# A change to a kernel

A Trainium2 kernel in raw Bass. Each change is traced through the code before it is run; then its result is given, and at the end why.

## The inputs

From the reference program:

~~~python
kernel_name = 'mk_seq_postln_d1_jaxref_r8_65ff3b'
~~~

The reference program's inputs, by name, type and shape:

~~~text
L0_attn_hidden_states: float32 [2, 1024, 128]
L0_attn_Wq: float32 [128, 128]
L0_attn_bq: float32 [128]
L0_attn_Wk: float32 [128, 128]
L0_attn_bk: float32 [128]
L0_attn_Wv: float32 [128, 128]
L0_attn_bv: float32 [128]
L0_ffn_ln1_g: float32 [128]
L0_ffn_ln1_b: float32 [128]
L0_ffn_ln2_g: float32 [128]
L0_ffn_ln2_b: float32 [128]
L0_ffn_wq: float32 [128, 128]
L0_ffn_bq: float32 [128]
L0_ffn_wk: float32 [128, 128]
L0_ffn_bk: float32 [128]
L0_ffn_wv: float32 [128, 128]
L0_ffn_bv: float32 [128]
L0_ffn_wo: float32 [128, 128]
L0_ffn_bo: float32 [128]
L0_ffn_gate_w: float32 [128, 8]
L0_ffn_gate_b: float32 [8]
L0_ffn_w1: float32 [8, 128, 512]
L0_ffn_b1: float32 [8, 512]
L0_ffn_w2: float32 [8, 512, 128]
L0_ffn_b2: float32 [8, 128]
~~~

## The kernel

This version passes the check below. Parts that the changes do not touch are left out, as marked.

~~~python
from contextlib import ExitStack
from itertools import zip_longest
import numpy as np
import concourse.bass as bass
from concourse import mybir
ALU = mybir.AluOpType
ACT = mybir.ActivationFunctionType
AX_X = mybir.AxisListType.X
F32 = mybir.dt.float32
I32 = mybir.dt.int32
BF16 = mybir.dt.bfloat16
P = 128
B, SEQ, HS = 2, 1024, 128
H, D = 16, 8
BLK = 64
TT = SEQ // P
G = B * TT
E, F = 8, 512
# ... lines 19 to 34 stand in the diff
ROOT_STEPS = 3
NQ = 4
ROWS6 = 6 * D
ROWS9 = ROWS6 + 3
NSLOT = 6
Q_HI, Q_MID, Q_LO = (0, 1, 2), (3, 4), (5,)
K_HI, K_MID, K_LO = (0, 3, 5), (1, 4), (2,)
NR, NE = 2, 3
RING = 8
ALL, LOW, UPP = (0, P), (0, BLK), (BLK, P)
# ... lines 45 to 83 left out
        L.max_acts.append(dict(tiles=(j, j + 1), n=320, mms=[m for i in (0, 1) for m in turns(
            lambda off: window(j + i, off, 512 * i))]))
    L.max_acts.append(dict(tiles=(TT - 1,), n=256, mms=turns(lambda off: window(TT - 1, off, 0))))
# ... lines 87 to 94 left out
    first = [dict(n=512, mms=[(ALL, i * P, (t * P, P), (0, 1, 0, P)) for i, t in enumerate(range(4 * s, 4 * s + 4))])
             for s in range(2)]
# ... lines 97 to 133 left out
    first, final = {}, {}
# ... lines 135 to 148 left out
NORM_STEPS = [("RES", 0, 0), ("RES", 1, 1)] + [("SUM", (0, i), 2 + i) for i in range(TT // 2)] + [("ROOT", 0, 6)] + \
    [("SCALE", (0, i), 9 + i) for i in range(TT // 2)]
NORM_LATE = [("SCALE", (1, i), 2 * i) for i in range(TT // 2)] + [("FBO", 0, 9), ("FBO", 1, 11)]
# ... lines 152 to 158 stand in the diff
def between(steps, li, b, t0, pace=1.0):
    return [(t0 + pace * t, 9, kind, li, b, k) for kind, k, t in steps]
def plan(layers):
# ... lines 162 to 170 left out
    acts, exp_at, exp_end, i = [], [], [], 0
    for v in range(2 * UNITS):
        li, u = divmod(v, UNITS)
# ... lines 174 to 181 left out
        first = min(j for j, at in enumerate(beats) if at >= half + LEAD - 0.5)
# ... lines 183 to 185 left out
        for j, steps in enumerate(L.exp_acts):
# ... lines 187 to 200 left out
        li, u = divmod(v, UNITS)
# ... lines 202 to 209 left out
    acts += between(QKV_STEPS, 1, 1, exp_end[UNITS - 1] + 46, 2.4)
    acts += between(NORM_LATE, 1, 1, exp_end[UNITS - 1] + 130, 2)
# ... lines 212 to 223 stand in the diff
        kind, li, u, k = key
# ... lines 225 to 227 left out
        elif kind in BY_DVE or key[:3] == ("PJQ", 0, 0):
            dve[key] = len(dve)
        elif kind in BY_ACT:
            act[key] = len(act)
    return dve, act
def build(nc, x, Wq, bq, Wk, bk, Wv, bv, ln1_g, ln1_b, ln2_g, ln2_b, fwq, fbq, fwk, fbk, fwv, fbv, fwo, fbo,
          gate_w, gate_b, w1, b1, w2, b2, out):
    LAYERS = [mark_ends(block_layer()), mark_ends(full_layer())]
    ACTS = plan(LAYERS)
    DRING, ARING = ring_tables(ACTS, LAYERS)
    with ExitStack() as ctx:
        def sb(name, shape, dt=F32):
            return ctx.enter_context(nc.sbuf_tensor(name, shape, dt))
        def pb(name, shape, dt=F32):
            return ctx.enter_context(nc.psum_tensor(name, shape, dt))
        def sem(name):
            return ctx.enter_context(nc.semaphore(name))
        X = sb("X", [P, G, HS])
        X1 = sb("X1", [P, G, HS])
        CTX = sb("CTX", [P, TT, B, H * D])
        XT = sb("XT", [P, G * P])
        HN2 = sb("HN2", [P, G, ROW])
        VST = sb("VST", [P, TT, B, H * D])
        QS = sb("QS", [P, B, NSLOT, 2, SEQ], BF16)
        QKT = sb("QKT", [P, NQ, 2, SEQ], BF16)
        TQ = [sb(f"TQ{i}", [P, 512]) for i in range(4)]
# ... lines 254 to 258 left out
        WO = sb("WO", [P, GATED])
# ... lines 260 to 264 left out
        GC2 = sb("GC2", [P, 3])
# ... lines 266 to 270 left out
        B2S = sb("B2S", [3, E * HS], BF16)
        B1C = sb("B1C", [P, E * FC])
        PIDX = sb("PIDX", [P, 1])
        RATIO = sb("RATIO", [P, TT])
        IDF = sb("IDF", [P, P])
# ... lines 276 to 281 left out
        MT = [sb(f"MT{i}", [6 * TT, P], BF16) for i in range(2)]
        OS = sb("OS", [P, 512])
        RS = sb("RS", [P, 32])
        ST = sb("ST", [P, G, 6])
        MV = sb("MV", [P, G, 2])
        VE = sb("VE", [P, G])
        SD = sb("SD", [P, G])
        RD = sb("RD", [P, G])
# ... lines 290 to 293 left out
        LM = sb("LM", [P, TT])
# ... lines 295 to 348 stand in the diff
        s_wt = sem("s_wt"); s_wready = sem("s_wready"); s_bscaled = sem("s_bscaled")
        s_dfill = sem("s_dfill"); s_dread = sem("s_dread"); s_afill = sem("s_afill"); s_aread = sem("s_aread")
# ... lines 351 to 354 left out
        s_av = sem("s_av"); s_oe = sem("s_oe"); s_rs = sem("s_rs")
        s_dve = sem("s_dve")
        s_var = sem("s_var"); s_stat = sem("s_stat"); s_norm = sem("s_norm")
# ... lines 358 to 372 stand in the diff
        LAST_MAX = [(len(L.max_acts) - 1, 1) for L in LAYERS]
        LAST_EXP = [(len(L.exp_steps) - 1, 0) for L in LAYERS]
        def before(per, v):
            return per[0] * min(v, UNITS) + per[1] * max(v - UNITS, 0)
# ... lines 377 to 383 left out
        def wait(eng, s, value):
            if value > 0:
                eng.wait_ge(s, value)
        def wait_out(eng, key):
            if key in DRING:
                eng.wait_ge(s_dread, DRING[key] + 1)
            else:
                eng.wait_ge(s_aread, ARING[key] + 1)
        def wait_filled(eng, key):
            if key in DRING:
                eng.wait_ge(s_dfill, DRING[key] + 1)
            else:
                eng.wait_ge(s_afill, ARING[key] + 1)
        def bank(key):
            return RB[DRING[key] % NR] if key in DRING else EX[ARING[key] % NE]
# ... lines 399 to 418 left out
        def _(sp):
# ... lines 420 to 440 left out
            for i, v in enumerate((ln2_g, ln2_b, fbo)):
                sp.dma_start(GC2[:, i:i + 1], v.unsqueeze(1)).then_inc(s_small, 16)
            for i, v in enumerate((ln1_g, ln1_b)):
# ... lines 444 to 455 stand in the diff
                    b = u // PAIRS
# ... lines 457 to 468 left out
                    for h, head in enumerate(heads_of(u)):
                        sp.dma_start(QKT[64 * h:64 * h + ROWS6, v % NQ, :, :].rearrange("r w t -> r (w t)"),
                                     QS[head * D:(head + 1) * D, b, :, :, :].rearrange("d s w t -> d (s w t)")
# ... lines 472 to 480 stand in the diff
                if kind == "MT":
                    wait_out(sp, (kind, li, u, k))
                    i, n = rows_of(v, k)[0], TT // (1 + li)
                    for h in range(2):
# ... lines 485 to 492 stand in the diff
                        sp.dma_start(B2S[i:i + 1, :], B2P[i][:]).then_inc(s_b2s, 16)
            for act_ in ACTS:
# ... lines 495 to 514 stand in the diff
            nc.gpsimd.memset(IDB[:], 0.0).then_inc(s_rank, 1)
# ... lines 516 to 538 left out
            for e in range(1, E):
                nc.gpsimd.memset(LESS[:, e, 0:e], float(P)).then_inc(s_less, 1)
# ... lines 541 to 550 stand in the diff
                    w, half = k
# ... lines 552 to 620 left out
                if kind == "SUMS":
                    pool.wait_ge(s_woe, 2 * u + k + 1)
                    g0 = u * TT + 4 * k
                    nc.gpsimd.tensor_tensor(HN2[:, g0:g0 + 4, HS:2 * HS], X[:, g0:g0 + 4, :], X1[:, g0:g0 + 4, :],
                                            ALU.add).then_inc(s_sums, 1)
                if kind == "SCAT":
# ... lines 627 to 637 stand in the diff
                        ins = nc.gpsimd.tensor_tensor(B2R[:].rearrange("p (e n) -> p e n", e=E),
# ... lines 639 to 642 left out
                    elif k == 2:
                        ins = nc.gpsimd.tensor_tensor(B2R[:], B2R[:], B2P[0][:], ALU.subtract)
                    elif k == 3:
                        ins = nc.gpsimd.tensor_copy(B2P[1][:], B2R[:])
                    else:
                        ins = nc.gpsimd.tensor_tensor(B2P[2][:], B2R[:], B2P[1][:], ALU.subtract)
# ... lines 649 to 663 left out
                if kind == "MS":
# ... lines 665 to 676 left out
                    nc.gpsimd.tensor_tensor(m[:, :, 2, :], r, m[:, :, 1, :], ALU.subtract).then_inc(s_split, 1)
            for act_ in ACTS:
# ... lines 679 to 690 stand in the diff
            nc.scalar.mul(WQKV[:, 0:HS], EX[2][:, 0:HS], SCALE).then_inc(s_wready, 1)
            nc.scalar.copy(WQKV[:, HS:3 * HS], EX[2][:, HS:3 * HS]).then_inc(s_wready, 1)
            scaled = [False]
            def do(kind, li, u, k):
# ... lines 695 to 728 left out
                if kind == "EXP":
                    j, h = k
                    for e in LAYERS[li].exp_acts[j]:
                        n = LAYERS[li].exp_steps[e]["n"]
                        at = before(NX, v) + e
                        if at >= RING:
                            old = at - RING
                            ov = old // NX[0] if old < UNITS * NX[0] else UNITS + (old - UNITS * NX[0]) // NX[1]
                            act.wait_ge(s_av, before(NAV, ov) + av_group_of(ov // UNITS, old - before(NX, ov)) + 1)
# ... lines 738 to 743 stand in the diff
                    (i, used), n = rows_of(v, k), 6 * TT // (1 + li)
                    wait(act, s_mrow[i], 32 * used)
                    nc.scalar.copy(MT[i][0:n, :], ps[:].bitcast(BF16)[0:n, 0:P]).then_inc(s_aread, 1)
                if kind == "SCALE" and (li, u) == (2, 1):
                    act.wait_ge(s_stat, 1)
                    for t in (2 * k[1], 2 * k[1] + 1):
                        g = u * TT + t
                        nc.scalar.activation(HN2[:, g, 0:HS], X[:, g, :], ACT.Identity, bias=NMR[:, t:t + 1],
                                             scale=RD[:, t:t + 1]).then_inc(s_norm, 1)
# ... lines 753 to 759 left out
                do(*act_)
# ... lines 761 to 784 stand in the diff
        def _(dve):
            chain = [0]
            def link(ins):
                chain[0] += 1
                ins.then_inc(s_dve, 1)
                dve.wait_ge(s_dve, chain[0])
            def step(ins):
                chain[0] += 1
                ins.then_inc(s_dve, 1)
# ... lines 794 to 799 left out
            def root_guess(v, y, t):
                link(nc.vector.tensor_scalar(t.bitcast(I32), v.bitcast(I32), 1, None, ALU.logical_shift_right))
                return nc.vector.tensor_scalar(y.bitcast(I32), t.bitcast(I32), -1.0, float(0x5f3759df), ALU.mult, ALU.add)
            def root(v, y, t):
                for _ in range(ROOT_STEPS):
                    link(nc.vector.scalar_tensor_tensor(t, y, -0.5, y, ALU.mult, ALU.mult))
                    link(nc.vector.tensor_tensor(t, t, v, ALU.mult))
                    link(nc.vector.scalar_tensor_tensor(y, t, 1.5, y, ALU.add, ALU.mult))
            def tiles_of(count, tl, s):
                link(nc.vector.tensor_tensor(CMP8[:], count.unsqueeze(2).broadcast_to([P, E, TT]),
                                             KC[:, 0:TT].unsqueeze(1).broadcast_to([P, E, TT]), ALU.is_gt))
                link(nc.vector.tensor_reduce(tl, CMP8[:], AX_X, ALU.add))
                link(nc.vector.tensor_tensor(CMP8[:], tl.unsqueeze(1).broadcast_to([P, E, E]), LESS[:], ALU.mult))
                link(nc.vector.tensor_reduce(s, CMP8[:], AX_X, ALU.add))
            def per_tile(x):
                return x.unsqueeze(1).broadcast_to([P, TT, E])
            def do(kind, li, u, k):
# ... lines 817 to 903 left out
                if kind == "ARG":
                    rank = per_tile(RANK[:])
# ... lines 906 to 912 stand in the diff
                    link(nc.vector.tensor_tensor(LG[:], LG[:], per_tile(GB[:]), ALU.add))
                    link(nc.vector.tensor_reduce(LM[:], LG[:], AX_X, ALU.max))
# ... lines 915 to 919 left out
                if kind == "CNT":
                    ps = bank((kind, li, u, k))
                    past = ps[:, 0:TT * E].rearrange("p (t e) -> p t e", e=E)
# ... lines 923 to 951 stand in the diff
                    if k == (0, 0):
# ... lines 953 to 959 left out
                if kind == "OT":
# ... lines 961 to 969 left out
                    nc.vector.tensor_tensor(CTX[:, :, b, 4 * p * D:4 * (p + 1) * D].rearrange("p t (r d) -> p t r d", d=D),
                                            cells[:, :, 0:D].rearrange("p (t r) d -> p t r d", r=4),
                                            RS[:].rearrange("p (t r) -> p t r", r=4).unsqueeze(3).broadcast_to([P, TT, 4, D]),
# ... lines 973 to 1022 stand in the diff
            pe.wait_ge(s_w, 16 * 3)
            for i in range(3):
                pe.transpose(EX[2][:, i * P:(i + 1) * P], WRAW[:, i, :], IDF[:]).then_inc(s_wt, 1)
            def claim(key):
                if key in DRING:
                    wait(pe, s_dread, DRING[key] - NR + 1)
                else:
                    wait(pe, s_aread, ARING[key] - NE + 1)
# ... lines 1031 to 1036 stand in the diff
                if n == 1:
                    return line[:, c0:c0 + width]
# ... lines 1039 to 1043 left out
            def do(kind, li, u, k):
# ... lines 1045 to 1113 left out
                if kind == "CNT":
# ... lines 1115 to 1117 left out
                    pe.matmul(ps[:, 0:n], TRI[:], oh, start=True, stop=False, skip_group_check=True)
                    for t in range(1, TT + 1):
# ... lines 1120 to 1125 stand in the diff
                    if k == 0:
# ... lines 1127 to 1188 left out
            for i, act_ in enumerate(ACTS):
# ... lines 1190 to 1195 left out
                else:
# ... lines 1197 to 1243 stand in the diff
_NAMES = ['L0_attn_' + n for n in _INS] + ['L0_ffn_' + n for n in _FFN]
def kernel(**inputs):
# ... lines 1246 to 1251 left out
    for name in _NAMES:
        a = _np.ascontiguousarray(inputs[name])
        arrays[f"in_{name}_dram"] = a
        args.append(nc.dram_tensor(f"in_{name}_dram", a.shape, _mybir.dt.from_np(a.dtype), kind="ExternalInput").ap())
# ... lines 1256 to 1259 left out
~~~

## The check

Each version is built for the chip and then run in the instruction-level simulator with its race detector on. The run must end, and the outputs must be finite and agree with the reference within bounds. A version can fail by a data race, a semaphore race, a deadlock, NaN or inf, wrong values, a read of memory that it has not written, or a refusal by the build. The simulator fills memory that was never written with NaN and refuses most reads of bytes that still belong to an earlier tile.

## Change 1, to the kernel above

~~~diff
--- before.py
+++ after.py
@@ -19,16 +19,16 @@
 FC = F // P
 PAIRS = H // 2
 UNITS = B * PAIRS
-SLOTS = G + E - 1
+SB = TT + E - 1
+SLOTS = B * SB
 ROW = 2 * HS + 1
 GATED = HS + E
-NHT, NYB, NYT = 4, 3, 12
-STAGED = 13
-CHUNKS = [(i, min(i + 4, SLOTS)) for i in range(0, SLOTS, 4)]
-SUM_CHUNKS = [(i, min(i + 8, SLOTS)) for i in range(0, SLOTS, 8)]
-NORM_GROUPS = [(0, 4), (4, 8), (8, 12), (12, 16), (16, 20), (20, 22), (22, 23)]
-W2_AT = F
-WEXP = F + FC * HS
+NHT, NTB, NYB = 4, 3, 4
+CHUNKS = [(i, min(i + 4, SB)) for i in range(0, SB, 4)]
+SUM_CHUNKS = [(0, 8), (8, SB)]
+NORM_GROUPS = ([(0, 4), (4, 8), (8, 12), (12, SB)], [(0, 4), (4, 8), (8, 11), (11, 13), (13, SB)])
+NW0, NW1 = 6, 8
+ROUTED = 4
 FAR = 4096
 SCALE = float(np.float32(1.0 / np.sqrt(D)))
 EPS = 1e-5
@@ -152,7 +152,20 @@
 POST_STEPS = [("CT", 0, 0), ("CT", 1, 2), ("WO", 0, 4), ("WO", 1, 6)] + \
     [("SUM", (0, i), 8 + i) for i in range(TT // 2)] + [("ROOT", 0, 12)] + \
     [("SCALE", (0, i), 17 + i) for i in range(TT // 2)] + [("SUMS", 0, 15), ("SUMS", 1, 16)]
-ROUTE_STEPS = [("ARG", 0, 0), ("CNT", 0, 4), ("SCAT", 0, 6)]
+ROUTE_STEPS = [("ARG", 0, 0), ("CNT", 0, 4), ("SCAT", 0, 6), ("EJ", 0, 7)]
+def last_steps():
+    steps = [("XG", 0, 0), ("CT", 1, 0), ("CT", 1, 1), ("UP", 0, 0), ("WO", 1, 0), ("WO", 1, 1)]
+    steps += [("SUM", 1, (0, i)) for i in range(TT // 2)] + [("ROOT", 1, 0), ("SUMS", 1, 0), ("SUMS", 1, 1)]
+    for n in range(1, SB + 1):
+        if n < SB:
+            if n % 4 == 0:
+                steps.append(("XG", 0, n // 4))
+            steps.append(("UP", 0, n))
+        if n == ROUTED:
+            steps += [("ARG", 1, 0)] + [("SCALE", 1, (0, i)) for i in range(TT // 2)] + \
+                [("CNT", 1, 0), ("SCAT", 1, 0), ("EJ", 1, 0)]
+        steps.append(("DN", 0, n - 1))
+    return steps
 UNIT_LEN = (9.0, 19.2)
 LEAD = 7.0
 START = 17.0
@@ -212,12 +225,11 @@
     acts += between(POST_STEPS, 2, 0, exp_end[UNITS + PAIRS - 1] + 4, 1.5)
     acts += between(ROUTE_STEPS, 2, 0, max_at[2 * UNITS] + 1.5)
     acts += [(max_at[UNITS + 2] + 10 + 4 * i, 9, "B2", 2, 0, i) for i in range(6)]
-    acts += between(POST_STEPS, 2, 1, exp_end[2 * UNITS - 1] + 100, 1)
-    acts += between(ROUTE_STEPS, 2, 1, exp_end[2 * UNITS - 1] + 130, 1)
+    acts += [(exp_end[2 * UNITS - 1] + 100 + i, 9, kind, 2, u, k) for i, (kind, u, k) in enumerate(last_steps())]
     acts.sort(key=lambda a: a[:2])
     return [a[2:] for a in acts]
 BY_DVE = ("MAX", "OT", "PJV", "WO", "FOLD", "CNT")
-BY_ACT = ("MT", "XT", "CT", "PJQ")
+BY_ACT = ("MT", "XT", "CT", "PJQ", "XG", "UP", "DN")
 def ring_tables(acts, layers):
     dve, act = {}, {}
     for key in acts:
@@ -295,54 +307,47 @@
         OH = sb("OH", [P, TT + 1, E], BF16)
         RANK = sb("RANK", [P, E])
         PREF = sb("PREF", [P, TT, E])
-        PAST = sb("PAST", [P, TT, E])
         CMP8 = sb("CMP8", [P, E, E])
         LESS = sb("LESS", [P, E, E])
         TL = [sb(f"TL{i}", [P, E]) for i in range(B)]
         S128 = [sb(f"S128{i}", [P, E]) for i in range(B)]
-        HOLE = sb("HOLE", [P, E])
-        FILL = sb("FILL", [P, E])
-        FRESH = sb("FRESH", [P, E])
-        OVER = sb("OVER", [P, E])
-        ENDS = sb("ENDS", [P, 2 * E])
+        ENDS = sb("ENDS", [P, E])
         POSF = sb("POSF", [P, G])
         POS = sb("POS", [P, G], mybir.dt.uint32)
-        EJF = sb("EJF", [P, SLOTS])
-        EJT = sb("EJT", [P, SLOTS])
+        EJF = sb("EJF", [P, SB])
         EJ = sb("EJ", [P, SLOTS], mybir.dt.int32)
         B1S = sb("B1S", [P, SLOTS, FC])
-        JC = sb("JC", [P, SLOTS])
+        JC = sb("JC", [P, G])
         KC = sb("KC", [P, G])
         TRI = sb("TRI", [P, P], BF16)
         ONESB = sb("ONESB", [P, P], BF16)
         ONES = sb("ONES", [P, P])
         ZERO = sb("ZERO", [P, ROW])
-        free = QS[:].rearrange("p b s w t -> p (b s w t)").bitcast(F32)
-        WA = free[:, 0:E * WEXP].rearrange("p (e w) -> p e w", e=E)
-        RSB = free[:, E * WEXP:E * WEXP + SLOTS * (HS + 1)].rearrange("p (s n) -> p s n", n=HS + 1)
-        XSB = QKT[:].rearrange("p i w t -> p (i w t)").bitcast(F32)[:, 0:SLOTS * HS].rearrange("p (s n) -> p s n", n=HS)
+        split = [QS[:, i].rearrange("p s w t -> p (s w t)").bitcast(F32) for i in range(B)]
         work = PR[:].rearrange("p a h q -> p (a h q)")
-        XST = work[:, 0:SLOTS * P]
-        o = SLOTS * P
-        HT = [work[:, o + i * F:o + (i + 1) * F] for i in range(NHT)]
-        o += NHT * F
-        YT = [work[:, o + i * HS:o + (i + 1) * HS] for i in range(NYT)]
-        o += NYT * HS
-        CMP = work[:, o:o + SLOTS * 2 * E].rearrange("p (s e) -> p s e", e=2 * E)
-        o += SLOTS * 2 * E
-        OHJ = work[:, o:o + SLOTS * E].rearrange("p (s e) -> p s e", e=E)
-        o += SLOTS * E
-        B1X = work[:, o:o + SLOTS * FC * E].rearrange("p (s c e) -> p s c e", c=FC, e=E)
-        homes = [VST[:].rearrange("p t b c -> p (t b c)"), CTX[:].rearrange("p t b c -> p (t b c)"), XT[:],
-                 X1[:].rearrange("p g c -> p (g c)"), X[:].rearrange("p g c -> p (g c)")]
-        W1S = ([t[:] for t in TQ] + [w[:, i * F:(i + 1) * F] for w in homes for i in range(4)])[:SLOTS]
+        units = QKT[:].rearrange("p i w t -> p (i w t)").bitcast(F32)
+        n_sorted, n_sums = SB * HS, SB * (HS + 1)
+        WA = split[0][:, 0:E * F].rearrange("p (e w) -> p e w", e=E)
+        W1S = [[split[0][:, (E + i) * F:(E + i + 1) * F] for i in range(4)] + [TQ[2][:], TQ[3][:]],
+               [work[:, i * F:(i + 1) * F] for i in range(NW1)]]
+        W1_PLACES = W1S[1] + [W1S[0][(n + 1) % NW0] for n in range(NW1, NW1 + NW0)] + W1S[1][:SB - NW1 - NW0]
+        XSB = [t[:, 0:n_sorted].rearrange("p (s n) -> p s n", n=HS) for t in (split[1], units)]
+        RSB = [t[:, n_sorted:n_sorted + n_sums].rearrange("p (s n) -> p s n", n=HS + 1) for t in (split[1], units)]
+        XST = [split[1][:, n_sorted + n_sums:2 * n_sorted + n_sums], work[:, NW1 * F:NW1 * F + n_sorted]]
+        o = NW1 * F + n_sorted
+        YT = [X[:, t, :] for t in range(TT)] + [CTX[:, t, 0, :] for t in range(TT)][:SB - TT] + \
+            [work[:, o + t * HS:o + (t + 1) * HS] for t in range(SB)]
+        HT = [t[:, i * F:(i + 1) * F] for t in (X1[:, 0:TT, :].rearrange("p g c -> p (g c)"), XT[:]) for i in range(2)]
+        B1X = TQ[0][:, 0:SB * FC * E].rearrange("p (s c e) -> p s c e", c=FC, e=E)
+        CMP = TQ[1][:, 0:SB * E].rearrange("p (s e) -> p s e", e=E)
+        OHJ = TQ[1][:, P:P + SB * E].rearrange("p (s e) -> p s e", e=E)
         IDS = sb("IDS", [P, SLOTS], mybir.dt.uint32)
         XS = nc.dram_tensor("sorted_rows", (SLOTS * P, ROW), F32).ap()
         EX = [pb(f"EX{i}", [P, 512]) for i in range(NE)]
         RB = [pb(f"RB{i}", [P, 1024]) for i in range(NR)]
         PO = pb("PO", [P, 512])
-        YB = [EX[i][:, 0:HS] for i in range(NYB)]
-        TB = [RB[i][:, k * 512:(k + 1) * 512] for i in range(NR) for k in range(2)]
+        TB = [RB[i][:, k * 512:(k + 1) * 512] for i in range(NR) for k in range(2)][:NTB]
+        YB = [t[:, 0:HS] for t in EX] + [RB[1][:, 512:512 + HS]]
         s_x = [sem(f"s_x{b}") for b in range(B)]; s_w = sem("s_w"); s_b = sem("s_b"); s_b0 = sem("s_b0")
         s_ones = sem("s_ones"); s_small = sem("s_small")
         s_ident = sem("s_ident"); s_init = sem("s_init"); s_const = sem("s_const"); s_rank = sem("s_rank")
@@ -358,15 +363,14 @@
         s_res = sem("s_res"); s_newton = sem("s_newton")
         s_woe = sem("s_woe"); s_oh = sem("s_oh"); s_xt = sem("s_xt"); s_xte = sem("s_xte")
         s_pos = sem("s_pos"); s_zero = sem("s_zero"); s_zeroed = sem("s_zeroed")
-        s_tri = sem("s_tri"); s_jc = sem("s_jc"); s_we = sem("s_we"); s_scat = sem("s_scat")
+        s_tri = sem("s_tri"); s_jc = sem("s_jc"); s_we = sem("s_we"); s_scat = [sem(f"s_scat{i}") for i in range(B)]
         s_gate = sem("s_gate"); s_fold = sem("s_fold"); s_rows = sem("s_rows"); s_ratio = sem("s_ratio")
         s_fbo = sem("s_fbo"); s_sums = sem("s_sums"); s_b2 = sem("s_b2"); s_b2r = sem("s_b2r"); s_b2s = sem("s_b2s"); s_less = sem("s_less")
-        s_xs = [sem(f"s_xs{i}") for i in range(len(CHUNKS))]
-        s_rsb = [sem(f"s_rsb{i}") for i in range(len(SUM_CHUNKS))]
-        s_ej = sem("s_ej"); s_wc = sem("s_wc"); s_wc1 = sem("s_wc1"); s_b1 = sem("s_b1"); s_h = sem("s_h"); s_hte = sem("s_hte"); s_ids = sem("s_ids")
-        s_y = sem("s_y"); s_ye = sem("s_ye")
-        s_back = [sem(f"s_back{i}") for i in range(NYT)]
-        s_fin = sem("s_fin")
+        s_xs = [[sem(f"s_xs{i}_{j}") for j in range(len(CHUNKS))] for i in range(B)]
+        s_rsb = [[sem(f"s_rsb{i}_{j}") for j in range(len(SUM_CHUNKS))] for i in range(B)]
+        s_w1 = [[sem(f"s_w1{i}_{j}") for j in range(SB)] for i in range(B)]
+        s_ej = sem("s_ej"); s_b1 = sem("s_b1"); s_h = sem("s_h"); s_hte = sem("s_hte"); s_ids = sem("s_ids")
+        s_y = sem("s_y"); s_ye = sem("s_ye"); s_fin = sem("s_fin"); s_back = sem("s_back")
         NX = [len(L.exp_steps) for L in LAYERS]
         NAV = [len(L.av_groups) for L in LAYERS]
         NKD = [len(L.kinds) for L in LAYERS]
@@ -444,12 +448,21 @@
                 sp.dma_start(GC[:, i:i + 1], v.unsqueeze(1)).then_inc(s_small, 16)
             sp.dma_start(B1R[:], b1.rearrange("e (c f) -> (e c) f", f=P)).then_inc(s_small, 16)
             sp.dma_start(B2R[:], b2.rearrange("e n -> (e n)").unsqueeze(0)).then_inc(s_b2r, 16)
-            def load_expert(e, first):
-                if first:
-                    sp.dma_start(WA[:, e, 0:F], w1[e]).then_inc(s_we, 16)
-                else:
-                    sp.dma_start(WA[:, e, W2_AT:WEXP].rearrange("p (c n) -> p c n", c=FC),
-                                 w2[e].rearrange("(c f) n -> f c n", c=FC)).then_inc(s_we, 16)
+            def load_second(e):
+                sp.dma_start(WA[:, e, :].rearrange("p (c n) -> p c n", c=FC),
+                             w2[e].rearrange("(c f) n -> f c n", c=FC)).then_inc(s_we, 16)
+            def load_first(b, n, place):
+                e = sp.value_load(EJ[0:1, b * SB + n:b * SB + n + 1], min_val=0, max_val=E - 1)
+                sp.dma_start(place, w1[bass.ds(e, 1), :, :].rearrange("o k f -> (o k) f")).then_inc(s_w1[b][n], 16)
+            def load_sorted(b):
+                r0 = b * SB
+                for i, (c0, c1) in enumerate(CHUNKS):
+                    sp.dma_start(XSB[b][:, c0:c1, :], XS[(r0 + c0) * P:(r0 + c1) * P, 0:HS]
+                                 .rearrange("(s p) n -> p s n", p=P)).then_inc(s_xs[b][i], 16)
+                    if i % 2:
+                        c0, c1 = SUM_CHUNKS[i // 2]
+                        sp.dma_start(RSB[b][:, c0:c1, :], XS[(r0 + c0) * P:(r0 + c1) * P, HS:ROW]
+                                     .rearrange("(s p) n -> p s n", p=P)).then_inc(s_rsb[b][i // 2], 16)
             def do(kind, li, u, k):
                 v = UNITS * li + u
                 if kind == "LOAD":
@@ -472,9 +485,10 @@
                                      ).then_inc(s_load[v % NQ], 16)
                     if v >= 2 * UNITS - 6:
                         sp.wait_ge(s_load[NQ - 1], 32 * (UNITS + PAIRS) // NQ)
-                        load_expert(v - (2 * UNITS - 6), True)
-                    if 2 <= v - UNITS < 2 + len(CHUNKS):
-                        c0, c1 = CHUNKS[v - UNITS - 2]
+                        load_second(v - (2 * UNITS - 6))
+                    if 2 <= v - UNITS < 2 + B * len(CHUNKS):
+                        i, j = divmod(v - UNITS - 2, len(CHUNKS))
+                        c0, c1 = (i * SB + c for c in CHUNKS[j])
                         sp.wait_ge(s_zero, 1)
                         sp.dma_start(XS[c0 * P:c1 * P, :].rearrange("(s p) n -> p s n", p=P),
                                      ZERO[:].unsqueeze(1).broadcast_to([P, c1 - c0, ROW])).then_inc(s_zeroed, 16)
@@ -485,8 +499,8 @@
                         row = 64 * h + ROWS6
                         sp.dma_start(QKT[row:row + 3, v % NQ, 0, n * k * P:n * (k + 1) * P].rearrange("s (t q) -> s t q", t=n),
                                      MT[i][h * 3 * n:(h + 1) * 3 * n, :]).then_inc(s_mrow[i], 16)
-                    if 2 * UNITS - 7 <= v < 2 * UNITS - 1 and k == 1:
-                        load_expert(v - (2 * UNITS - 7), False)
+                    if 2 * UNITS - 3 <= v < 2 * UNITS - 1 and k == 1:
+                        load_second(6 + v - (2 * UNITS - 3))
                 if kind == "B2" and k == 5:
                     sp.wait_ge(s_b2, 5)
                     for i in range(3):
@@ -495,20 +509,29 @@
                 do(*act_)
             for i in range(NQ):
                 sp.wait_ge(s_load[i], 32 * (2 * UNITS // NQ))
+            sp.wait_ge(s_split4, 5 * 4 * 3)
+            sp.wait_ge(s_ej, 1)
+            for n in range(NW0):
+                load_first(0, n, W1S[0][n])
+            sp.wait_ge(s_scat[0], 16 * TT)
+            load_sorted(0)
+            for n in range(NW0, SB):
+                wait_filled(sp, ("UP", 2, 0, n - NW0))
+                load_first(0, n, W1S[0][n % NW0])
+            sp.wait_ge(s_av, before(NAV, 2 * UNITS))
+            sp.wait_ge(s_ej, 2)
+            for n in range(NW1):
+                load_first(1, n, W1S[1][n])
+            sp.wait_ge(s_scat[1], 16 * TT)
             wait_filled(sp, ("EXP", 1, UNITS - 1, LAST_EXP[1]))
-            for e in range(6, E):
-                load_expert(e, True)
-                load_expert(e, False)
-            sp.wait_ge(s_scat, 16 * G)
-            for i, (c0, c1) in enumerate(CHUNKS):
-                sp.dma_start(XSB[:, c0:c1, :],
-                             XS[c0 * P:c1 * P, 0:HS].rearrange("(s p) n -> p s n", p=P)).then_inc(s_xs[i], 16)
-                if i % 2:
-                    c0, c1 = SUM_CHUNKS[i // 2]
-                    sp.dma_start(RSB[:, c0:c1, :],
-                                 XS[c0 * P:c1 * P, HS:ROW].rearrange("(s p) n -> p s n", p=P)).then_inc(s_rsb[i // 2], 16)
-            for i in range(NYT):
-                sp.wait_ge(s_back[i], 16 * len(range(i, SLOTS, NYT)))
+            load_sorted(1)
+            for n in range(NW1, SB):
+                if n < NW1 + NW0:
+                    wait_filled(sp, ("UP", 2, 0, n + 1))
+                else:
+                    sp.wait_ge(s_h, n - NW1 - NW0 + 1)
+                load_first(1, n, W1_PLACES[n])
+            sp.wait_ge(s_back, 16 * SLOTS)
         @block.gpsimd
         def _(pool):
             nc.gpsimd.memset(IDF[:], 0.0).then_inc(s_rank, 1)
@@ -541,10 +564,10 @@
             pool.wait_ge(s_tri, 3)
             nc.gpsimd.affine_select(out=TRI[:], in_=TRI[:], compare_op=ALU.is_gt, fill=0.0, base=0,
                                     pattern=[[1, P]], channel_multiplier=-1).then_inc(s_tri, 1)
-            for j in range(SLOTS):
+            for j in range(G):
                 nc.gpsimd.memset(JC[:, j:j + 1], float(j)).then_inc(s_jc, 1)
-            pool.wait_ge(s_jc, SLOTS)
-            nc.gpsimd.tensor_scalar(KC[:], JC[:, 0:G], float(P), None, ALU.mult).then_inc(s_jc, 1)
+            pool.wait_ge(s_jc, G)
+            nc.gpsimd.tensor_scalar(KC[:], JC[:], float(P), None, ALU.mult).then_inc(s_jc, 1)
             def do(kind, li, u, k):
                 v = UNITS * li + u
                 if kind == "PJQ" and (li, u) == (0, 0):
@@ -627,11 +650,11 @@
                     pool.wait_ge(s_rows, 3)
                     pool.wait_ge(s_sums, 2 * (u + 1))
                     pool.wait_ge(s_norm, TT * (5 + u))
-                    pool.wait_ge(s_zeroed, 16 * len(CHUNKS))
+                    pool.wait_ge(s_zeroed, 16 * B * len(CHUNKS))
                     pool.wait_ge(s_pos, u + 1)
                     for g in range(u * TT, (u + 1) * TT):
                         pool.indirect_dma_start(out=XS, out_offset=bass.IndirectOffsetOnAxis(ap=POS[:, g:g + 1], axis=0),
-                                                in_=HN2[:, g, :], in_offset=None).then_inc(s_scat, 16)
+                                                in_=HN2[:, g, :], in_offset=None).then_inc(s_scat[u], 16)
                 if kind == "B2" and k < 5:
                     if k == 0:
                         pool.wait_ge(s_b2r, 16)
@@ -679,12 +702,13 @@
                 do(*act_)
             rows = out.rearrange("b s c -> (b s) c")
             for n in range(SLOTS):
-                if n % 8 == 0:
-                    pool.wait_ge(s_ids, n // 8 + 1)
+                i, j = divmod(n, SB)
+                if j % 8 == 0:
+                    pool.wait_ge(s_ids, 2 * i + j // 8 + 1)
                 pool.wait_ge(s_fin, n + 1)
                 pool.indirect_dma_start(out=rows, out_offset=bass.IndirectOffsetOnAxis(ap=IDS[:, n:n + 1], axis=0),
-                                        in_=YT[n % NYT], in_offset=None, bounds_check=B * SEQ - 1,
-                                        oob_is_err=False).then_inc(s_back[n % NYT], 16)
+                                        in_=YT[n], in_offset=None, bounds_check=B * SEQ - 1,
+                                        oob_is_err=False).then_inc(s_back, 16)
         @block.scalar
         def _(act):
             act.wait_ge(s_wt, 3)
@@ -738,6 +762,30 @@
                         key = (kind, li, u, (e, h))
                         wait_filled(act, key)
                         nc.scalar.activation(PR[:, at % RING, h, 0:n], bank(key)[:, 0:n], ACT.Exp).then_inc(s_aread, 1)
+                if kind == "XG":
+                    c0, c1 = CHUNKS[k]
+                    ps = bank((kind, li, u, k))
+                    wait_filled(act, (kind, li, u, k))
+                    nc.scalar.activation(XST[0][:, c0 * P:c1 * P], ps[:, 0:(c1 - c0) * P], ACT.Identity,
+                                         bias=GC2[:, 1:2], scale=GC2[:, 0:1]).then_inc(s_aread, 1)
+                if kind == "UP":
+                    ps = bank((kind, li, u, k))
+                    if k == 0:
+                        act.wait_ge(s_b1, 1)
+                        act.wait_ge(s_sums, 2)
+                        act.wait_ge(s_norm, TT * 5)
+                        wait_filled(act, ("WO", 2, 0, 1))
+                    if k >= NHT:
+                        wait_filled(act, ("DN", li, u, k - NHT))
+                    wait_filled(act, (kind, li, u, k))
+                    for f in range(FC):
+                        ins = nc.scalar.activation(HT[k % NHT][:, f * P:(f + 1) * P], ps[:, f * P:(f + 1) * P], ACT.Relu,
+                                                   bias=B1S[:, k, f:f + 1])
+                    ins.then_inc(s_aread, 1)
+                if kind == "DN":
+                    ps = bank((kind, li, u, k))
+                    wait_filled(act, (kind, li, u, k))
+                    nc.scalar.copy(YT[k], ps[:, 0:HS]).then_inc(s_aread, 1)
                 if kind == "MT":
                     ps = bank((kind, li, u, k))
                     wait_filled(act, (kind, li, u, k))
@@ -761,24 +809,19 @@
             def sorted_columns(q):
                 c0, c1 = CHUNKS[q]
                 act.wait_ge(s_xt, q + 1)
-                nc.scalar.activation(XST[:, c0 * P:c1 * P], PO[:, 0:(c1 - c0) * P], ACT.Identity,
+                nc.scalar.activation(XST[1][:, c0 * P:c1 * P], PO[:, 0:(c1 - c0) * P], ACT.Identity,
                                      bias=GC2[:, 1:2], scale=GC2[:, 0:1]).then_inc(s_xte, 1)
-            act.wait_ge(s_we, 16 * 2 * E)
-            act.wait_ge(s_ej, 1)
-            wait_out(act, ("WO", 2, 1, 1))
-            act.wait_ge(s_sums, 2 * B)
-            act.wait_ge(s_norm, TT * 6)
-            for n in range(STAGED):
-                e = act.value_load(EJ[0:1, n:n + 1], min_val=0, max_val=E - 1)
-                nc.scalar.copy(W1S[n].unsqueeze(1), WA[:, bass.ds(e, 1), 0:F]).then_inc(s_wc, 1)
             sorted_columns(0)
-            act.wait_ge(s_b1, 1)
-            for n in range(SLOTS):
+            act.wait_ge(s_b1, 2)
+            for n in range(SB):
                 act.wait_ge(s_h, n + 1)
-                wait(act, s_y, n - NHT + 1)
+                if n < NHT:
+                    wait_filled(act, ("DN", 2, 0, SB + n - NHT))
+                else:
+                    act.wait_ge(s_y, n - NHT + 1)
                 for f in range(FC):
-                    nc.scalar.activation(HT[n % NHT][:, f * P:(f + 1) * P], TB[n % NHT][:, f * P:(f + 1) * P], ACT.Relu,
-                                         bias=B1S[:, n, f:f + 1]).then_inc(s_hte, 1)
+                    nc.scalar.activation(HT[(SB + n) % NHT][:, f * P:(f + 1) * P], TB[n % NTB][:, f * P:(f + 1) * P],
+                                         ACT.Relu, bias=B1S[:, SB + n, f:f + 1]).then_inc(s_hte, 1)
                 if n % 4 == 0 and n // 4 + 1 < len(CHUNKS):
                     sorted_columns(n // 4 + 1)
         @block.vector
@@ -906,7 +949,7 @@
                     if u == 0:
                         dve.wait_ge(s_newton, 4 * ROOT_STEPS * 3)
                         dve.wait_ge(s_less, E)
-                        dve.wait_ge(s_jc, SLOTS + 1)
+                        dve.wait_ge(s_jc, G + 1)
                     wait_out(dve, ("WO", li, u, 1))
                     link(nc.vector.tensor_tensor(LG[:], ZL[:, u * TT:(u + 1) * TT, :],
                                                  RD[:, 0:TT].unsqueeze(2).broadcast_to([P, TT, E]), ALU.mult))
@@ -923,29 +966,30 @@
                     count = ps[:, TT * E:(TT + 1) * E]
                     tl, s = TL[u][:], S128[u][:]
                     wait_filled(dve, (kind, li, u, k))
-                    if u == 0:
-                        tiles_of(count, tl, s)
-                        step(nc.vector.tensor_tensor(FILL[:], s, count, ALU.add))
-                        step(nc.vector.scalar_tensor_tensor(HOLE[:], tl, float(P), count, ALU.mult, ALU.subtract))
-                        nc.vector.tensor_tensor(PREF[:], past, per_tile(s), ALU.add).then_inc(s_dread, 1)
-                        link(nc.vector.scalar_tensor_tensor(ENDS[:, 0:E], s, 1.0 / P, tl, ALU.mult, ALU.add))
-                        wait_out(dve, (kind, li, u, k))
-                    else:
-                        link(nc.vector.tensor_tensor(OVER[:], count, HOLE[:], ALU.subtract))
-                        step(nc.vector.tensor_tensor(PAST[:], past, per_tile(HOLE[:]), ALU.is_ge))
-                        nc.vector.tensor_tensor(PREF[:], past, per_tile(FILL[:]), ALU.add).then_inc(s_dread, 1)
-                        tiles_of(OVER[:], tl, s)
-                        wait_out(dve, (kind, li, u, k))
-                        link(nc.vector.tensor_tensor(FRESH[:], FRESH[:], s, ALU.add))
-                        link(nc.vector.tensor_tensor(PAST[:], PAST[:], per_tile(FRESH[:]), ALU.mult))
-                        link(nc.vector.tensor_tensor(PREF[:], PREF[:], PAST[:], ALU.add))
+                    tiles_of(count, tl, s)
+                    nc.vector.scalar_tensor_tensor(PREF[:], past, float(u * SB * P), per_tile(s), ALU.add,
+                                                   ALU.add).then_inc(s_dread, 1)
+                    wait_out(dve, (kind, li, u, k))
                     link(nc.vector.tensor_tensor(PREF[:], PREF[:], OH[:, 0:TT, :], ALU.mult))
                     link(nc.vector.tensor_reduce(POSF[:, u * TT:(u + 1) * TT], PREF[:], AX_X, ALU.add))
                     nc.vector.tensor_copy(POS[:, u * TT:(u + 1) * TT], POSF[:, u * TT:(u + 1) * TT]).then_inc(s_pos, 1)
+                if kind == "EJ":
+                    n0, n1 = u * SB, (u + 1) * SB
                     if u == 0:
-                        link(nc.vector.scalar_tensor_tensor(FRESH[:], ENDS[:, E - 1:E].broadcast_to([P, E]), float(P),
-                                                            HOLE[:], ALU.mult, ALU.subtract))
-                        link(nc.vector.tensor_tensor(FRESH[:], FRESH[:], FILL[:], ALU.subtract))
+                        dve.wait_ge(s_split4, 5 * 4 * 3)
+                    link(nc.vector.scalar_tensor_tensor(ENDS[:], S128[u][:], 1.0 / P, TL[u][:], ALU.mult, ALU.add))
+                    link(nc.vector.tensor_tensor(CMP, ENDS[:].unsqueeze(1).broadcast_to([P, SB, E]),
+                                                 JC[:, 0:SB].unsqueeze(2).broadcast_to([P, SB, E]), ALU.is_le))
+                    link(nc.vector.tensor_reduce(EJF[:], CMP, AX_X, ALU.add))
+                    link(nc.vector.tensor_scalar(EJF[:], EJF[:], float(E - 1), None, ALU.min))
+                    nc.vector.tensor_copy(EJ[:, n0:n1], EJF[:]).then_inc(s_ej, 1)
+                    link(nc.vector.tensor_tensor(OHJ, EJF[:].unsqueeze(2).broadcast_to([P, SB, E]),
+                                                 JC[:, 0:E].unsqueeze(1).broadcast_to([P, SB, E]), ALU.is_equal))
+                    link(nc.vector.tensor_tensor(B1X, OHJ.unsqueeze(2).broadcast_to([P, SB, FC, E]),
+                                                 B1C[:].rearrange("p (e c) -> p c e", e=E).unsqueeze(1)
+                                                 .broadcast_to([P, SB, FC, E]), ALU.mult))
+                    nc.vector.tensor_reduce(B1S[:, n0:n1, :], B1X, AX_X, ALU.add).then_inc(s_b1, 1)
+                    dve.wait_ge(s_b1, u + 1)
                 if kind == "MAX":
                     m, h = k
                     st = LAYERS[li].max_acts[m]
@@ -973,50 +1017,32 @@
                                             ALU.mult).then_inc(s_dread, 1)
             for act_ in ACTS:
                 do(*act_)
-            link(nc.vector.scalar_tensor_tensor(ENDS[:, E:2 * E], S128[1][:], 1.0 / P, TL[1][:], ALU.mult, ALU.add))
-            link(nc.vector.tensor_scalar(ENDS[:, E:2 * E], ENDS[:, E:2 * E], ENDS[:, E - 1:E], None, ALU.add))
-            link(nc.vector.tensor_tensor(CMP, ENDS[:].unsqueeze(1).broadcast_to([P, SLOTS, 2 * E]),
-                                         JC[:].unsqueeze(2).broadcast_to([P, SLOTS, 2 * E]), ALU.is_le))
-            link(nc.vector.tensor_reduce(EJF[:], CMP, AX_X, ALU.add))
-            link(nc.vector.tensor_scalar(EJT[:], EJF[:], float(E), float(-E), ALU.is_ge, ALU.mult))
-            link(nc.vector.tensor_tensor(EJF[:], EJF[:], EJT[:], ALU.add))
-            link(nc.vector.tensor_scalar(EJF[:], EJF[:], float(E - 1), None, ALU.min))
-            nc.vector.tensor_copy(EJ[:], EJF[:]).then_inc(s_ej, 1)
-            link(nc.vector.tensor_tensor(OHJ, EJF[:].unsqueeze(2).broadcast_to([P, SLOTS, E]),
-                                         JC[:, 0:E].unsqueeze(1).broadcast_to([P, SLOTS, E]), ALU.is_equal))
-            link(nc.vector.tensor_tensor(B1X, OHJ.unsqueeze(2).broadcast_to([P, SLOTS, FC, E]),
-                                         B1C[:].rearrange("p (e c) -> p c e", e=E).unsqueeze(1)
-                                         .broadcast_to([P, SLOTS, FC, E]), ALU.mult))
-            nc.vector.tensor_reduce(B1S[:], B1X, AX_X, ALU.add).then_inc(s_b1, 1)
-            dve.wait_ge(s_ej, 1)
-            dve.wait_ge(s_we, 16 * 2 * E)
-            dve.wait_ge(s_sums, 2 * B)
-            dve.wait_ge(s_norm, TT * 6)
-            for n in range(STAGED, SLOTS):
-                e = dve.value_load(EJ[0:1, n:n + 1], min_val=0, max_val=E - 1)
-                nc.vector.tensor_copy(W1S[n].unsqueeze(1), WA[:, bass.ds(e, 1), 0:F]).then_inc(s_wc1, 1)
-            for g0, g1 in NORM_GROUPS:
-                for n in range(g0, g1):
-                    yt = YT[n % NYT]
-                    wait(dve, s_back[n % NYT], 16 * (n // NYT))
-                    if n % 8 == 0:
-                        c0, c1 = SUM_CHUNKS[n // 8]
-                        dve.wait_ge(s_rsb[n // 8], 16)
-                        nc.vector.tensor_scalar(IDS[:, c0:c1], RSB[:, c0:c1, HS], float(FAR), None,
-                                                ALU.add).then_inc(s_ids, 1)
-                    dve.wait_ge(s_y, n + 1)
-                    nc.vector.tensor_tensor(yt, YB[n % NYB], RSB[:, n, 0:HS], ALU.add).then_inc(s_ye, 1)
-                    dve.wait_ge(s_ye, n + 1)
-                    link(nc.vector.bn_stats(ST[:, n % G, :], yt))
-                    link(nc.vector.bn_aggr(MV[:, n % G, :], ST[:, n % G, :]))
-                w = slice(g0 % G, g0 % G + g1 - g0)
-                link(nc.vector.tensor_scalar(VE[:, w], MV[:, w, 1], EPS, None, ALU.add))
-                link(root_guess(VE[:, w], RD[:, w], SD[:, w]))
-                root(VE[:, w], RD[:, w], SD[:, w])
-                for n in range(g0, g1):
-                    yt, i = YT[n % NYT], n % G
-                    nc.vector.tensor_scalar(yt, yt, MV[:, i, 0:1], RD[:, i:i + 1],
-                                            ALU.subtract, ALU.mult).then_inc(s_fin, 1)
+            for i in range(B):
+                for g0, g1 in NORM_GROUPS[i]:
+                    for n in range(g0, g1):
+                        yt = YT[i * SB + n]
+                        if n % 8 == 0:
+                            c0, c1 = SUM_CHUNKS[n // 8]
+                            dve.wait_ge(s_rsb[i][n // 8], 16)
+                            nc.vector.tensor_scalar(IDS[:, i * SB + c0:i * SB + c1], RSB[i][:, c0:c1, HS], float(FAR), None,
+                                                    ALU.add).then_inc(s_ids, 1)
+                        if i == 0:
+                            wait_out(dve, ("DN", 2, 0, n))
+                            link(nc.vector.tensor_tensor(yt, yt, RSB[0][:, n, 0:HS], ALU.add))
+                        else:
+                            dve.wait_ge(s_y, n + 1)
+                            nc.vector.tensor_tensor(yt, YB[n % NYB], RSB[1][:, n, 0:HS], ALU.add).then_inc(s_ye, 1)
+                            dve.wait_ge(s_ye, n + 1)
+                        link(nc.vector.bn_stats(ST[:, n, :], yt))
+                        link(nc.vector.bn_aggr(MV[:, n, :], ST[:, n, :]))
+                    w = slice(g0, g1)
+                    link(nc.vector.tensor_scalar(VE[:, w], MV[:, w, 1], EPS, None, ALU.add))
+                    link(root_guess(VE[:, w], RD[:, w], SD[:, w]))
+                    root(VE[:, w], RD[:, w], SD[:, w])
+                    for n in range(g0, g1):
+                        yt = YT[i * SB + n]
+                        nc.vector.tensor_scalar(yt, yt, MV[:, n, 0:1], RD[:, n:n + 1],
+                                                ALU.subtract, ALU.mult).then_inc(s_fin, 1)
         @block.tensor
         def _(pe):
             pe.wait_ge(s_ident, 2)
@@ -1031,6 +1057,13 @@
                 return bank(key)
             def filling(key):
                 return s_dfill if key in DRING else s_afill
+            expert = []
+            def second(y, h, e):
+                for f in range(FC):
+                    pe.matmul(y, h[:, f * P:(f + 1) * P], WA[:, bass.ds(e, 1), f * HS:(f + 1) * HS],
+                              start=(f == 0), stop=False)
+                return pe.matmul(y, ONESB[0:3, :], B2S[:].rearrange("r (e n) -> r e n", e=E)[:, bass.ds(e, 1), :],
+                                 start=False, stop=True)
             def columns(v, h, w, rows, of):
                 c0, n, apart, width = of
                 line = QKT[64 * h:64 * h + rows, v % NQ, w, :]
@@ -1120,6 +1153,31 @@
                         ins = pe.matmul(ps[:, t * E:n], ONESB[:], oh[:, 0:n - t * E], start=False, stop=t == TT,
                                         skip_group_check=True)
                     ins.then_inc(s_dfill, 1)
+                if kind == "XG":
+                    c0, c1 = CHUNKS[k]
+                    pe.wait_ge(s_xs[u][k], 16)
+                    ps = claim((kind, li, u, k))
+                    for t in range(c0, c1):
+                        ins = pe.transpose(ps[:, (t - c0) * P:(t - c0 + 1) * P], XSB[u][:, t, :], IDF[:])
+                    ins.then_inc(s_afill, 1)
+                if kind == "UP":
+                    if k == 0:
+                        pe.wait_ge(s_ej, 1)
+                    expert.append(pe.value_load(EJ[0:1, k:k + 1], min_val=0, max_val=E - 1))
+                    wait_out(pe, ("XG", li, u, k // 4))
+                    pe.wait_ge(s_w1[u][k], 16)
+                    ps = claim((kind, li, u, k))
+                    for f in range(FC):
+                        ins = pe.matmul(ps[:, f * P:(f + 1) * P], W1S[0][k % NW0][:, f * P:(f + 1) * P],
+                                        XST[0][:, k * P:(k + 1) * P], start=True, stop=True)
+                    ins.then_inc(s_afill, 1)
+                if kind == "DN":
+                    if k == 0:
+                        pe.wait_ge(s_we, 16 * E)
+                        pe.wait_ge(s_b2s, 16 * 3)
+                    wait_out(pe, ("UP", li, u, k))
+                    ps = claim((kind, li, u, k))
+                    second(ps[:, 0:HS], HT[k % NHT], expert[k]).then_inc(s_afill, 1)
                 if kind == "AV":
                     L = LAYERS[li]
                     gr = L.av_groups[k]
@@ -1197,47 +1255,37 @@
                     do(*act_)
             def columns_of(q):
                 c0, c1 = CHUNKS[q]
-                pe.wait_ge(s_xs[q], 16)
+                pe.wait_ge(s_xs[1][q], 16)
                 wait(pe, s_xte, q)
                 for t in range(c0, c1):
-                    ins = pe.transpose(PO[:, (t - c0) * P:(t - c0 + 1) * P], XSB[:, t, :], IDF[:])
+                    ins = pe.transpose(PO[:, (t - c0) * P:(t - c0 + 1) * P], XSB[1][:, t, :], IDF[:])
                 ins.then_inc(s_xt, 1)
             def up(n):
                 pe.wait_ge(s_xte, n // 4 + 1)
-                if n < STAGED:
-                    pe.wait_ge(s_wc, n + 1)
-                else:
-                    pe.wait_ge(s_wc1, n - STAGED + 1)
-                wait(pe, s_hte, (n - NHT + 1) * FC)
+                pe.wait_ge(s_w1[1][n], 16)
+                wait(pe, s_hte, (n - NTB + 1) * FC)
                 for f in range(FC):
-                    ins = pe.matmul(TB[n % NHT][:, f * P:(f + 1) * P], W1S[n][:, f * P:(f + 1) * P],
-                                    XST[:, n * P:(n + 1) * P], start=True, stop=True)
+                    ins = pe.matmul(TB[n % NTB][:, f * P:(f + 1) * P], W1_PLACES[n][:, f * P:(f + 1) * P],
+                                    XST[1][:, n * P:(n + 1) * P], start=True, stop=True)
                 ins.then_inc(s_h, 1)
-            def down(n, e):
+            def down(n):
+                if n == 0:
+                    pe.wait_ge(s_aread, len(ARING))
                 pe.wait_ge(s_hte, (n + 1) * FC)
                 wait(pe, s_ye, n - NYB + 1)
-                for f in range(FC):
-                    pe.matmul(YB[n % NYB], HT[n % NHT][:, f * P:(f + 1) * P],
-                              WA[:, bass.ds(e, 1), W2_AT + f * HS:W2_AT + (f + 1) * HS],
-                              start=(f == 0), stop=False)
-                pe.matmul(YB[n % NYB], ONESB[0:3, :], B2S[:].rearrange("r (e n) -> r e n", e=E)[:, bass.ds(e, 1), :],
-                          start=False, stop=True).then_inc(s_y, 1)
-            pe.wait_ge(s_aread, len(ARING))
+                second(YB[n % NYB], HT[(SB + n) % NHT], expert[SB + n]).then_inc(s_y, 1)
             pe.wait_ge(s_dread, len(DRING))
             pe.wait_ge(s_oe, UNITS)
-            pe.wait_ge(s_we, 16 * 2 * E)
-            pe.wait_ge(s_ej, 1)
-            pe.wait_ge(s_b2s, 16 * 3)
+            pe.wait_ge(s_ej, 2)
             columns_of(0)
-            expert = []
-            for n in range(SLOTS + 2):
-                if n < SLOTS:
-                    expert.append(pe.value_load(EJ[0:1, n:n + 1], min_val=0, max_val=E - 1))
+            for n in range(SB + 2):
+                if n < SB:
+                    expert.append(pe.value_load(EJ[0:1, SB + n:SB + n + 1], min_val=0, max_val=E - 1))
                     up(n)
                     if n % 4 == 1 and n // 4 + 1 < len(CHUNKS):
                         columns_of(n // 4 + 1)
                 if n > 1:
-                    down(n - 2, expert[n - 2])
+                    down(n - 2)
 _INS = ['hidden_states', 'Wq', 'bq', 'Wk', 'bk', 'Wv', 'bv']
 _FFN = ['ln1_g', 'ln1_b', 'ln2_g', 'ln2_b', 'wq', 'bq', 'wk', 'bk', 'wv', 'bv', 'wo', 'bo', 'gate_w', 'gate_b',
         'w1', 'b1', 'w2', 'b2']
~~~

### Trace

1. The hunks in diff order.
- Constants: SB = 8+8-1 = 15, SLOTS = 30, CHUNKS (0,4),(4,8),(8,12),(12,15), SUM_CHUNKS (0,8),(8,15), NHT 4, NTB 3, NYB 4, NW0 6, NW1 8.
- Schedule: ROUTE_STEPS gains EJ. `last_steps` interleaves the batch 0 expert work (XG, UP, DN) with the batch 1 post steps. XG, UP and DN join the ACT ring.
- Buffers: PAST, HOLE, FILL, FRESH, OVER, EJT go. WA, W1S, XSB, RSB, XST, YT, HT, B1X, CMP, OHJ move. YB gains a bank and TB loses one.
- Semaphores: `s_scat`, `s_xs`, `s_rsb` per batch, 30 of `s_w1`, one `s_back`. `s_wc` and `s_wc1` go.
- SP: `load_second`, `load_first`, `load_sorted`, zeroing for v = 18..25, new tail.
- Pool: JC has 16 columns, SCAT counts per batch, output loop over 30 slots.
- ACT: XG, UP, DN branches; the staging copies go.
- DVE: simpler CNT, new EJ, final loop over two batches.
- PE: `second`, XG, UP, DN, new tail.

2. Do the aliases fit? `split[0]` holds 6*2*1024 bf16 = 6144 fp32. WA takes 0:4096 and four W1 places end at 12*512 = 6144. `split[1]`: XSB 0:1920, RSB 1920:3855, XST[0] 3855:5775, within 6144. `units` has 4096 and ends at 3855. `work`: W1 0:4096, XST[1] to 6016, YT to 7936; the declaration of PR is left out, though the old layout used 2944+2048+1536+368+184+736 = 7816. RING 8 by 2 heads by 512 columns (EXP writes up to a bank) would give 8192. TQ[0] holds B1X, 480 of 512; TQ[1] holds CMP 0:120 and OHJ 128:248. YT has 8+7+15 = 30 entries.

3. Slot arithmetic. `tiles_of` gives ceil(count/128); 1024 rows over 8 experts need at most 15 tiles. PREF adds `float(u * SB * P)`, 1920 for batch 1, so positions stay below 3840, the rows of XS. EJ counts ENDS <= j and clamps to 7. PREF has one PSUM input and one broadcast SBUF input, legal on VectorE. Zeroing at v-16 = 2..9 gives i,j = (0,0)..(1,3), eight DMAs; SCAT waits `16 * B * len(CHUNKS)` = 128. An unused row has index 0+4096, above 2047, so it is dropped.

4. WA. `load_second` runs for v = 26..31 with e = 0..5, and at MT v = 29, 30 with e = 6, 7: eight DMAs, and PE waits `s_we, 16 * E`. Could a load of QS batch 0 still be reading? Only `s_load[NQ-1]` >= 192 is waited, which covers v = 23. The lanes of v = 20, 21, 22 are reused by loads 24, 25, 26, whose guards are among omitted lines; the old expert loads used the same bytes under the same wait. The remaining writes to `split[0]` and `split[1]` come after `s_load[i]` >= 256 for all four.

5. Batch 0 W1 places. n = 0..5 load after `s_ej` 1 and `s_split4` 60. n = 6 waits UP 0 and takes place 0; n = 14 waits UP 8 and takes place 2. UP k reads `k % NW0` after its own `s_w1[0][k]`. Is there a cycle? Load 8 needs UP 2, and UP 8 needs load 8: none. DVE reuses TQ[0] and TQ[1] only, while W1 uses TQ[2] and TQ[3].

6. Batch 1 W1 places. n = 0..7 go to PR after `s_av` reaches its total. n = 8 takes `W1S[0][3]` after UP 9 (9%6 = 3); n = 10 takes 5 after UP 11; n = 13 takes 2 after UP 14. n = 14 takes `W1S[1][0]` after `s_h` 1, which `up(0)` posts. `s_h` is raised by batch 1 alone. The place count 8+6+1 = 15 matches.

7. HT and YT overlay X1, XT and X of batch 0. Can an old reader be live? ACT at UP 0 waits `s_sums` 2, `s_norm` 40 and the fill of WO(2,0,1), so SUMS has read X and X1, SCALE has read X, and the WO matmuls have read XT. CT of batch 1 must use XT columns 1024 up; its column expression is left out, and XT is declared `G * P` wide. YT[8..14] is CTX batch 0, last read by CT(2,0), earlier on PE.

8. HT reuse. UP 4 waits DN 0. In the tail n = 0 uses HT[15%4] = HT[3] and waits DN 11, whose lane is 3; n = 3 uses lane 2 and waits DN 14, lane 2. n = 4 waits `s_y` 1. UP increments only on the fourth activation. The Trainium skill's PSUM page calls the ScalarE queue strict FIFO with engine-attached updates on completion, so the fourth follows the earlier ones.

9. ACT ring. PE fills and ACT drains in the order of ACTS: at n = 4 it is XG 1, UP 4, ARG, SCALE, CNT, SCAT, EJ, DN 3. UP 4 needs XG 1 drained and DN 0 filled, both earlier. CNT needs ARG on DVE, which needs nothing later. XG 0 needs SP, which needs EJ(0), SCAT(0) and the loads, all earlier. No cycle.

10. The removed `dve.wait_ge(s_norm, TT * 6)` guarded RD. ACT's SCALE(2,1) reads `RD[:, t:t + 1]` for t = 0..7, while the final DVE loop rewrites RD[:, 0:4]. Does anything order them? The first group runs n = 0..3 and waits `wait_out(dve, ("DN", 2, 0, n))` for n = 3 before `root_guess`. DN 3 stands after all four SCALE steps in `last_steps`. With ScalarE FIFO, its `s_aread` increment follows those reads. This closes, by one place in the list.

11. PSUM in the tail. TB uses both RB[0] banks and the first of RB[1]; YB uses three EX banks and the second of RB[1]. `up(3)` waits `s_hte` 4, the evacuation of n = 0. `down(4)` waits `s_ye` 1. The first `down` waits `s_aread` for the whole ring, and `s_dread` is complete before any `up`. No bank is shared by a writer and a reader that no wait orders. The batch 0 RSB add works in place and is linked before bn_stats.

12. EJ. JC is covered by the ARG wait of 17. CMP, EJF, OHJ and B1X are linked; EJ(1) follows `dve.wait_ge(s_b1, u + 1)`, so its scratch is free. B1C is read earlier than before; its producer is among omitted lines. Readers of EJ wait `s_ej` 1 or 2 by batch.

13. Output. Pool waits `s_ids` 2*i + j//8 + 1, giving 1, 2, 3, 4, and `s_fin` n+1. `s_back` is waited only at its full 480, so intermediate mixing is harmless. No YT slot is reused.

14. Build limits. Semaphores rise by roughly twenty against the 256 on the core, of which some are reserved; the printed names stay below. Held expert values on PE rise from 23 to 30 and SP gains 30; the Trainium skill does not give a register limit.

15. No fault was found. The riskiest access is the RD rewrite in the final DVE loop against SCALE of batch 1, closed by `wait_out(dve, ("DN", 2, 0, n))` at n = 3. Residual doubt lies in omitted lines (XT columns, B1C, PR size) and in register count. The forecast is a pass.

Verdict before the run: it passes the check (chance of passing: 77 in 100).

### Result

The version passed the check. It also gave the right result on a Trainium2 chip.

## Why change 1 passed

A near version failed with a data race:

~~~text
PsumBankConflict: PSUM bank conflict (core 0): PE WRITE(EX0) and the earlier DVE READ(EX0) both use PSUM bank 0, partitions 0-31, and nothing orders them: the earlier instruction is DVE instruction #749 and engine PE is only synchronized with DVE instructions through #637.
Prior Instruction I-6164 : DVE TensorTensor wait:S[s_y]>=1 out=[dt.float32@PR_set+6016:[[8192, 128], [1, 128]]] in=[dt.float32@EX0_set:[[512, 128], [1, 128]], dt.float32@QKT_set+1920:[[4096, 128], [1, 128]]] op=AluOpType.add  update:S[s_ye]++1
[cut]
~~~

From that version to this one:

~~~diff
--- before.py
+++ after.py
@@ -24,5 +24,5 @@
 ROW = 2 * HS + 1
 GATED = HS + E
-NHT, NYB = 4, 6
+NHT, NTB, NYB = 4, 3, 4
 CHUNKS = [(i, min(i + 4, SB)) for i in range(0, SB, 4)]
 SUM_CHUNKS = [(0, 8), (8, SB)]
@@ -347,6 +347,6 @@
         RB = [pb(f"RB{i}", [P, 1024]) for i in range(NR)]
         PO = pb("PO", [P, 512])
-        YB = [EX[i % NE][:, i // NE * HS:(i // NE + 1) * HS] for i in range(NYB)]
-        TB = [RB[i][:, k * 512:(k + 1) * 512] for i in range(NR) for k in range(2)]
+        TB = [RB[i][:, k * 512:(k + 1) * 512] for i in range(NR) for k in range(2)][:NTB]
+        YB = [t[:, 0:HS] for t in EX] + [RB[1][:, 512:512 + HS]]
         s_x = [sem(f"s_x{b}") for b in range(B)]; s_w = sem("s_w"); s_b = sem("s_b"); s_b0 = sem("s_b0")
         s_ones = sem("s_ones"); s_small = sem("s_small")
@@ -821,5 +821,5 @@
                     act.wait_ge(s_y, n - NHT + 1)
                 for f in range(FC):
-                    nc.scalar.activation(HT[(SB + n) % NHT][:, f * P:(f + 1) * P], TB[n % NHT][:, f * P:(f + 1) * P],
+                    nc.scalar.activation(HT[(SB + n) % NHT][:, f * P:(f + 1) * P], TB[n % NTB][:, f * P:(f + 1) * P],
                                          ACT.Relu, bias=B1S[:, SB + n, f:f + 1]).then_inc(s_hte, 1)
                 if n % 4 == 0 and n // 4 + 1 < len(CHUNKS):
@@ -1264,7 +1264,7 @@
                 pe.wait_ge(s_xte, n // 4 + 1)
                 pe.wait_ge(s_w1[1][n], 16)
-                wait(pe, s_hte, (n - NHT + 1) * FC)
+                wait(pe, s_hte, (n - NTB + 1) * FC)
                 for f in range(FC):
-                    ins = pe.matmul(TB[n % NHT][:, f * P:(f + 1) * P], W1_PLACES[n][:, f * P:(f + 1) * P],
+                    ins = pe.matmul(TB[n % NTB][:, f * P:(f + 1) * P], W1_PLACES[n][:, f * P:(f + 1) * P],
                                     XST[1][:, n * P:(n + 1) * P], start=True, stop=True)
                 ins.then_inc(s_h, 1)
~~~

The easiest place to break is the PSUM handover from PE to DVE in the batch 1 tail. `YB = [t[:, 0:HS] for t in EX] + [RB[1][:, 512:512 + HS]]` gives each of the four outputs its own bank, and `[:NTB]` keeps TB out of the fourth. `wait(pe, s_ye, n - NYB + 1)` then covers the previous user of the bank: `down(4)` reuses EX0 and waits for `s_ye` 1, posted by the DVE read of n = 0.

The near version had NYB = 6 and packed two outputs into each EX bank. YB[0] was EX0 columns 0:128 and YB[3] was EX0 columns 128:256. `down(3)` computed 3 - 6 + 1 = -2, so it waited for no `s_ye`. The message names the DVE add with `wait:S[s_y]>=1`, input EX0 and output PR+6016, which is YT[15], so n = 0. The PE write is not named; it is likely `down(3)`.

The deciding rule is in the message and on the Trainium skill's PSUM page: accesses by two engines to one bank and quadrant collide even at disjoint columns. TB's count had to fall to three as well, with `n - NTB + 1` making `up(3)` wait for `s_hte` 4.

The trace in hindsight. The forecast was right. Step 11 decided it: it assigns three EX banks plus the second bank of RB[1] to YB, and recounts `down(4)` at `s_ye` 1 and `up(3)` at `s_hte` 4, both correct. Steps 4, 7 and 12 leaned on left-out lines (QS load guards, the XT columns, the producer of B1C); step 14 left the register count open. The pass settles these doubts for the simulator and the build, and the chip gave the right result. Step 2's inferred PR size of 8192 is confirmed by the near version's message, and YT ends at 7936. Step 10's ordering of the RD rewrite through DN 3 also recounts correctly.

To carry over. When a change alters how many PSUM output slots PE and DVE rotate through, map each slot to its bank and check that the reuse wait covers the last reader of that bank, not merely of those columns.
